# A change to a kernel

A Trainium2 kernel in Tile for eight cores. Each change is traced through the code before it is run; then its result is given, and at the end why.

## The inputs

From the reference program:

~~~python
kernel_name = 'mk_metaformer_d1_conv_nhwc256_r2_0e5ce5'
~~~

The reference program's inputs, by name, type and shape, before any split over the cores:

~~~text
x: bfloat16 [1, 192, 192, 128]
L0_conv_l_pair: bfloat16 [1, 192, 192, 128]
L0_conv_protein_pair: bfloat16 [1, 192, 192, 128]
L0_conv_inter_pair: bfloat16 [1, 192, 192, 128]
L0_conv_z_mask: bfloat16 [1, 192, 192]
L0_conv_ln_g: bfloat16 [128]
L0_conv_ln_b: bfloat16 [128]
L0_conv_lnc_g: bfloat16 [64]
L0_conv_lnc_b: bfloat16 [64]
L0_conv_Wg1: bfloat16 [128, 64]
L0_conv_bg1: bfloat16 [64]
L0_conv_Wg2: bfloat16 [128, 64]
L0_conv_bg2: bfloat16 [64]
L0_conv_Wg3: bfloat16 [128, 64]
L0_conv_bg3: bfloat16 [64]
L0_conv_W1: bfloat16 [128, 64]
L0_conv_b1: bfloat16 [64]
L0_conv_W2: bfloat16 [128, 64]
L0_conv_b2: bfloat16 [64]
L0_conv_W3: bfloat16 [128, 64]
L0_conv_b3: bfloat16 [64]
L0_conv_Wend: bfloat16 [128, 128]
L0_conv_bend: bfloat16 [128]
L0_conv_Wsum: bfloat16 [64, 128]
L0_conv_bsum: bfloat16 [128]
L0_ffn_Wr: bfloat16 [128, 8]
L0_ffn_br: bfloat16 [8]
L0_ffn_W1: bfloat16 [8, 128, 256]
L0_ffn_b1: bfloat16 [8, 256]
L0_ffn_W2: bfloat16 [8, 256, 128]
L0_ffn_b2: bfloat16 [8, 128]
L0_ffn_gamma: bfloat16 [128]
L0_ffn_beta: bfloat16 [128]
~~~

## The kernel

This version passes the check below. Parts that the changes do not touch are left out, as marked.

~~~python
import concourse.bass as bass
import concourse.tile as tile
from concourse import mybir
from concourse.libnrt import PhysicalAddress, logical_to_physical_core_id
from concourse.kernels.custom_comms.operand import get_peer_info
from concourse.masks import make_identity
A = mybir.ActivationFunctionType
ALU = mybir.AluOpType
AX = mybir.AxisListType
BF = mybir.dt.bfloat16
F32 = mybir.dt.float32
I32 = mybir.dt.int32
RG = [list(range(8))]
MAGIC = float(0x5F3759DF)
NTOK = 192 * 192
CAP = 5760.0
def input_shard_spec():
    s = ("core_a", "core_b", "hbm")
    return {
        "x": (None, s, None, None),
        "L0_conv_inter_pair": (None, s, None, None),
        "L0_conv_z_mask": (None, s, None),
        "L0_conv_l_pair": (None, None, s, None),
        "L0_conv_protein_pair": (None, None, s, None),
    }
def kernel(tc, ins, outs):
    nc = tc.nc
    V, S, P, T, SP = nc.vector, nc.scalar, nc.gpsimd, nc.tensor, nc.sync
# ... lines 29 to 33 left out
    ):
        wk = tc.sbuf_pool(name="work", bufs=2)
        wk_cm, wk = wk, wk.__enter__()
        sm_cm = tc.psum_pool(name="small", bufs=1)
        smp = sm_cm.__enter__()
        class _Tr:
            tile = staticmethod(lambda sh, dt, name, tag: smp.tile(sh, dt, name=name, tag=tag, bufs=2 if tag == "tr" else 1))
        class _St:
            tile = staticmethod(lambda sh, dt, name, tag: smp.tile(sh, dt, name=name, tag="st", bufs=1))
        trp, stp = _Tr, _St
        def mm(n=128, name="mm"):
            return mmp.tile([128, 2, 512], F32, name=name, tag="mm")
        ident = cst.tile([128, 128], BF, name="ident")
        make_identity(nc, ident[:])
        xv = ins["x"][:, :, :, :].rearrange("b r s c -> (b r s) c")
        ipv = ins["L0_conv_inter_pair"][:, :, :, :].rearrange("b r s c -> (b r s) c")
        ppv = ins["L0_conv_protein_pair"][:, :, :, :].rearrange("b i k c -> (b i) k c")
        lpv = ins["L0_conv_l_pair"][:, :, :, :].rearrange("b i k c -> (b i) k c")
        def load_row(v, u, nm):
            t = wk.tile([128, 2, 6, 128], BF, name=nm, tag="nat", bufs=4)
            SP.dma_start(
                out=t[:], in_=v[1536 * u:1536 * u + 1536, :].rearrange("(h p a) c -> p h a c", h=2, p=128)
            )
            return t
        def load_col(v, u, nm, perm):
            t = wk.tile([96, 2, 8, 128], BF, name=nm, tag="nat", bufs=4)
            if perm:
                for hi in range(2):
                    SP.dma_start(out=t[:, hi], in_=v[:, 8 * u:8 * u + 8, :].rearrange(
                        "(a h b) k c -> h a b k c", h=2, b=4)[hi])
                return t
            SP.dma_start(out=t[:], in_=v[:, 8 * u:8 * u + 8, :].rearrange("(i p) k c -> p i k c", p=96))
            return t
        x_nat = [load_row(xv, u, f"x_nat{u}") for u in range(3)]
        mrow = cst.tile([1, 24 * 192], BF, name="mrow")
        SP.dma_start(out=mrow[:], in_=ins["L0_conv_z_mask"][:, :, :].rearrange("b r s -> b (r s)"))
        mnat = cst.tile([24, 192], BF, name="mnat")
        SP.dma_start(out=mnat[:], in_=ins["L0_conv_z_mask"][:, :, :].rearrange("b r s -> (b r) s"))
        wraw = cst.tile([128, 512], BF, name="wraw")
        rows = cst.tile([1, 1408], BF, name="rows")
# ... lines 74 to 90 left out
        def row(n):
            o, w = offs[n]
            return rows[:, o:o + w]
        m_hc = big.tile([128, 3, 768], BF, name="m_hc", offset=49152)
# ... lines 95 to 99 left out
        wsraw = cst.tile([64, 128], BF, name="wsraw")
        S.dma_start(out=wsraw[:], in_=ins["L0_conv_Wsum"][:, :])
        cmat = cst.tile([128, 128], BF, name="cmat")
        V.tensor_scalar(cmat[:], ident[:], 1.0 / 128, None, ALU.subtract)
        cmat64 = cst.tile([64, 64], BF, name="cmat64")
        V.tensor_scalar(cmat64[:], ident[0:64, 0:64], 1.0 / 64, None, ALU.subtract)
        ones = cst.tile([8, 128], BF, name="ones")
        V.memset(ones[:], 1.0)
        inv = cst.tile([128, 1], BF, name="inv")
        V.memset(inv[:], 1.0 / 128)
        ind2 = cst.tile([128, 2], BF, name="ind2")
# ... lines 111 to 113 left out
        pc = stp.tile([128, 512], F32, name="pc", tag="st")
# ... lines 115 to 118 left out
        lncol = cst.tile([128, 4], F32, name="lncol")
        V.tensor_copy(lncol[:, 0:2], pc[:, 0:2])
        V.tensor_copy(lncol[0:64, 2:4], pc[0:64, 2:4])
        lnb = cst.tile([128, 2], BF, name="lnb")
        V.tensor_copy(lnb[:, 0:1], pc[:, 1:2])
        V.tensor_copy(lnb[0:64, 1:2], pc[0:64, 3:4])
        wscl = cst.tile([128, 512], BF, name="wscl")
# ... lines 126 to 128 left out
        wc = cst.tile([128, 512], BF, name="wc")
        S.copy(wc[:], pw[:, 0, :])
        pb = stp.tile([128, 512], F32, name="pb", tag="st")
# ... lines 132 to 141 left out
        colb = cst.tile([128, 8], F32, name="colb")
        V.tensor_copy(colb[:], pb[:, 0:8])
        pr = stp.tile([128, 512], F32, name="pr", tag="st")
# ... lines 145 to 147 left out
        row2 = cst.tile([1, 4, 128], BF, name="row2")
        for j in range(4):
            V.tensor_copy(row2[:, j, :], pr[0:1, 0:128])
        wss = cst.tile([64, 128], BF, name="wss")
        V.tensor_scalar(wss[:], wsraw[:], lncol[0:64, 2:3], None, ALU.mult)
        pws = stp.tile([128, 512], F32, name="pws", tag="st")
        for h in range(2):
            T.matmul(pws[64 * h:64 * h + 64, 0:128], cmat64[:], wss[:], start=True, stop=True)
        wsc = cst.tile([128, 128], BF, name="wsc")
        V.tensor_copy(wsc[:], pws[:, 0:128])
        def var_of(m, e2, n, pt, eps):
            m2 = wk.tile([128, 64], F32, name="nwm2", tag="nwm2", bufs=2)
            S.activation(m2[:pt, :n], m, A.Square)
            v = wk.tile([128, 64], F32, name="nwv", tag="nwv", bufs=3)
            V.scalar_tensor_tensor(v[:pt, :n], e2, eps, m2[:pt, :n], ALU.add, ALU.subtract)
            return v
        def newton(m, e2, n, pt, dst, eps, gain=1.0):
            rsqrt_of(var_of(m, e2, n, pt, eps), n, pt, dst, gain)
        def rsqrt_of(v, n, pt, dst, gain=1.0):
            y = wk.tile([128, 64], F32, name="nwy", tag="nwy", bufs=2)
            t = wk.tile([128, 64], F32, name="nwt", tag="nwt", bufs=2)
            w = wk.tile([128, 64], F32, name="nww", tag="nww", bufs=2)
            yi = y[:pt, :n].bitcast(I32)
            V.tensor_scalar(t[:pt, :n].bitcast(I32), v[:pt, :n].bitcast(I32), 1, None, ALU.logical_shift_right)
            V.tensor_scalar(yi, t[:pt, :n].bitcast(I32), -1.0, MAGIC, ALU.mult, ALU.add)
            V.scalar_tensor_tensor(t[:pt, :n], y[:pt, :n], 1.0, y[:pt, :n], ALU.mult, ALU.mult)
            V.tensor_tensor(t[:pt, :n], t[:pt, :n], v[:pt, :n], ALU.mult)
            V.tensor_scalar(w[:pt, :n], t[:pt, :n], 0.375 * gain, -1.25 * gain, ALU.mult, ALU.add)
            V.tensor_tensor(w[:pt, :n], w[:pt, :n], t[:pt, :n], ALU.mult)
            V.scalar_tensor_tensor(dst, w[:pt, :n], 1.875 * gain, y[:pt, :n], ALU.add, ALU.mult)
        GX = (1.0 + 1e-5) ** -0.5
        EX = 1e-11 / (1.0 + 1e-5)
        def bcast(rs, h, name):
            bc = trp.tile([128, 768], BF, name=name, tag="bc")
            for a in range(6):
                T.transpose(bc[:, 128 * a:128 * a + 128], rs[:, h, a:a + 1].to_broadcast([128, 128]), ident[:])
            return bc
        def stat_unit(st, u, tiles, pt, raw_t, sqeng):
            nt = len(tiles[0])
            raws = []
            for h in range(2):
                tr = trp.tile([128, 768], BF, name="tr", tag="tr")
                for a in range(nt):
                    T.transpose(tr[:, a * pt:(a + 1) * pt], tiles[h][a], ident[:pt, :pt])
                raw = raw_t(h)
                if pt == 128:
                    S.copy(raw.rearrange("p (t a) -> p t a", a=6), tr[:].rearrange("p (a t) -> p t a", a=6))
                else:
                    S.copy(raw, tr[:])
                sq = wk.tile([128, 768], BF, name="sq", tag="sq", bufs=3)
                (P if sqeng[h] == "p" else V).tensor_tensor(sq[:], raw, raw, ALU.mult)
                for a in range(6):
                    T.matmul(st[:, 12 * u + 6 * h + a, 0:1], raw[:, a * 128:(a + 1) * 128], inv[:], start=True, stop=True)
                    T.matmul(st[:, 12 * u + 6 * h + a, 1:2], sq[:, a * 128:(a + 1) * 128], inv[:], start=True, stop=True)
                raws.append(raw)
            return raws
        def rstd_of(st, eps, gain):
            rs = wk.tile([128, 6, 6], BF, name="rs", tag="rs", bufs=2)
            newton(st[:, :, 0], st[:, :, 1], 36, 128, rs[:].rearrange("p b a -> p (b a)"), eps, gain)
            return rs
        def scale_unit(raws, rs, u, xs):
            for h in range(2):
                bc = bcast(rs, 2 * u + h, "bc")
                V.tensor_tensor(xs[:, 768 * h:768 * h + 768], raws[h], bc[:], ALU.mult)
        def gate(xs, gi, vi, dst):
            G = mm(name="G")
            W = mm(name="Vv")
            for j in range(2):
                for h in range(2):
                    c0 = 768 * h + 384 * j
                    T.matmul(G[64 * h:64 * h + 64, j, 0:384], wc[:, 64 * gi:64 * gi + 64], xs[:, c0:c0 + 384],
                             start=True, stop=True)
            for j in range(2):
                for h in range(2):
                    c0 = 768 * h + 384 * j
                    T.matmul(W[64 * h:64 * h + 64, j, 0:384], wc[:, 64 * vi:64 * vi + 64], xs[:, c0:c0 + 384],
                             start=True, stop=True)
            sg = wk.tile([128, 2, 384], BF, name="sg", tag="sg", bufs=3)
            S.activation(sg[:], G[:, :, 0:384], A.Sigmoid, bias=colb[:, gi:gi + 1])
            V.scalar_tensor_tensor(dst.rearrange("p (j n) -> p j n", j=2), W[:, :, 0:384], colb[:, vi:vi + 1],
                                   sg[:], ALU.add, ALU.mult)
        d_ab1 = big.tile([96, 2, 8, 192], BF, name="d_ab1", offset=0)
        d_ab2 = big.tile([96, 2, 8, 192], BF, name="d_ab2", offset=6144)
        d_pp = big.tile([96, 2, 8, 192], BF, name="d_pp", offset=12288)
        d_lp = big.tile([96, 2, 8, 192], BF, name="d_lp", offset=18432)
        recv = big.tile([128, 12, 192], BF, name="recv", offset=73728)
        ssum = big.tile([9, 8], F32, name="ssum", offset=96768)
        shared = [d_ab1, d_ab2, d_pp, d_lp, recv, ssum]
        with tc.collective(replica_groups=RG, shared_outs=[t[:] for t in shared], sems=7) as cc:
            sems = cc.sems
            xraw = big.tile([128, 6, 768], BF, name="xraw", offset=78336)
            xs_x = big.tile([128, 24 * 192], BF, name="xs_x", offset=58368)
            s_ab1 = wk.tile([128, 3, 768], BF, name="s_ab1", tag="s_gate", bufs=2)
            s_ab2 = big.tile([96, 2, 8, 8, 24], BF, name="s_ab2", offset=24576)
            pm = stp.tile([128, 512], F32, name="pm", tag="st")
# ... lines 243 to 246 left out
            mask2 = cst.tile([96, 2, 24], BF, name="mask2")
            V.tensor_copy(mask2[:], pm[0:96, 0:48].rearrange("p (h r) -> p h r", h=2))
            def send_units(dst, src, u, sem):
                n = 0
                for h in range(2):
                    n += cc.remote_dma_broadcast_einops(
                        dst[32 * u:32 * u + 32, h],
                        src[64 * h:64 * h + 64, u].rearrange("c (k n) -> c k n", k=4),
                        remote_sem=sem, rearrange="R (S c) k n -> S (R k) c n")
                return n
            rawc = lambda h: wk.tile([128, 768], BF, name="rawc", tag="rawc", bufs=11)[:]
            def x_stat(st, u):
                nat = x_nat[u]
                return stat_unit(st, u, [[nat[:, h, a] for a in range(6)] for h in range(2)], 128,
                                 lambda h: xraw[:, 2 * u + h], "vp")
            def x_rest(u, raws, rs):
                scale_unit(raws, rs, u, xs_x[:, 1536 * u:1536 * u + 1536])
                ab1 = wk.tile([128, 768], BF, name="ab1", tag="ab1", bufs=2)
                gate(xs_x[:, 1536 * u:1536 * u + 1536], 0, 1, ab1[:])
                P.tensor_tensor(s_ab1[:, u], ab1[:], m_hc[:, u], ALU.mult)
                for hr in range(2):
                    r0 = 8 * u + 4 * hr
                    Q = mm(name="Q")
                    for h in range(2):
                        T.matmul(Q[0:96, h, :], ones[0:1, 0:96], row2[:].rearrange("o a b -> o (a b)"),
                                 start=True, stop=False)
                        for j in range(4):
                            lhs = xs_x[:, (r0 + j) * 192:(r0 + j + 1) * 192].rearrange(
                                "p (m h) -> p h m", h=2)[:, h]
                            T.matmul(Q[0:96, h, 128 * j:128 * j + 128], lhs, wc[:, 128:256],
                                     start=False, stop=j == 3)
                    Qv = Q[0:96].rearrange("p h (j g c) -> p h j g c", j=4, g=2)
                    sg2 = wk.tile([96, 2, 4, 64], BF, name="sg2", tag="sg2", bufs=2)
                    S.activation(sg2[:], Qv[:, :, :, 0, :], A.Sigmoid)
                    for h in range(2):
                        V.tensor_tensor(
                            s_ab2[:, h, :, :, 12 * hr + 4 * u:12 * hr + 4 * u + 4].rearrange("p s c r -> p r s c"),
                            Qv[:, h, :, 1, :].rearrange("p j (s c) -> p j s c", s=8),
                            sg2[:, h].rearrange("p j (s c) -> p j s c", s=8), ALU.mult)
                if u == 2:
                    tot = 0
                    for u2 in range(3):
                        tot += send_units(d_ab1, s_ab1, u2, sems[0])
                    cc.wait_inc(sems[0], tot, acquire=[d_ab1[:]])
                    s_ab2m = big.tile([96, 2, 8, 8 * 24], BF, name="s_ab2m", offset=30720)
                    for h in range(2):
                        P.tensor_tensor(
                            s_ab2m[:, h].rearrange("p s (c r) -> p (s c) r", r=24),
                            s_ab2[:, h].rearrange("p s c r -> p (s c) r"),
                            mask2[:, h:h + 1, :].to_broadcast([96, 64, 24]), ALU.mult)
                    n = cc.remote_dma_broadcast_einops(d_ab2[:], s_ab2m[:], remote_sem=sems[1],
                                                       rearrange="R p h S f -> S p h R f")
                    cc.wait_inc(sems[1], n, acquire=[d_ab2[:]])
            sg_t = {}
            def c_stat(v, nm, st, u):
                if u == 0:
                    sg_t[nm] = wk.tile([128, 3, 768], BF, name="s_" + nm, tag="s_gate", bufs=2)
                nat = load_col(v, u, f"{nm}_nat{u}", nm == "pp")
                return stat_unit(st, u, [[nat[:, i2, 4 * h + k if nm == "pp" else 2 * k + h] for k in range(4)
                                   for i2 in range(2)] for h in range(2)], 96, rawc, "vp")
            def c_rest(nm, gi, vi, dst, sem, u, raws, rs):
                xs = wk.tile([128, 1536], BF, name="xs_" + nm, tag="xs_c", bufs=2)
                scale_unit(raws, rs, u, xs[:])
                gate(xs, gi, vi, sg_t[nm][:, u])
                if u == 2:
                    tot = 0
                    if nm == "pp":
                        for u2 in range(3):
                            tot += send_units(dst, sg_t[nm], u2, sem)
                    else:
                        for h in range(2):
                            tot += cc.remote_dma_broadcast_einops(
                                dst[:, h], sg_t[nm][64 * h:64 * h + 64].rearrange("c u (k n) -> c (u k) n", k=4),
                                remote_sem=sem, rearrange="R (S c) k n -> S (R k) c n")
                    cc.wait_inc(sem, tot, acquire=[dst[:]])
            abip = big.tile([128, 3, 768], BF, name="abip", offset=67584)
            gm = big.tile([128, 6, 768], BF, name="gm", offset=87552)
            def ip_stat(st, u):
                nat = load_row(ipv, u, f"ip_nat{u}")
                return stat_unit(st, u, [[nat[:, h, a] for a in range(6)] for h in range(2)], 128, rawc, "vp")
            def ip_rest(u, raws, rs):
                xs_ip = wk.tile([128, 1536], BF, name="xs_ip", tag="xs_c", bufs=2)
                scale_unit(raws, rs, u, xs_ip[:])
                gip = wk.tile([128, 768], BF, name="gip", tag="gip", bufs=2)
                gate(xs_ip, 0, 1, gip[:])
                P.tensor_tensor(abip[:, u], ab3m[u][:], gip[:], ALU.mult)
            ab3m = {}
            def x_late(u):
                ab3 = wk.tile([128, 768], BF, name="ab3", tag="ab1", bufs=2)
                gate(xs_x[:, 1536 * u:1536 * u + 1536], 4, 5, ab3[:])
                ab3m[u] = wk.tile([128, 768], BF, name="ab3m", tag="ab3m", bufs=3)
                P.tensor_tensor(ab3m[u][:], ab3[:], m_hc[:, u], ALU.mult)
                for h in range(2):
                    b = 2 * u + h
                    E = mm(name="E")
                    for j in range(2):
                        c0 = 768 * b + 384 * j
                        T.matmul(E[:, j, 0:384], wc[:, 384:512], xs_x[:, c0:c0 + 384], start=True, stop=True)
                    S.activation(gm[:, b].rearrange("p (j n) -> p j n", j=2), E[:, :, 0:384], A.Sigmoid,
                                 bias=colb[:, 6:7])
            tensors = [
                (x_stat, x_rest, EX, GX),
                (lambda st, u: c_stat(lpv, "lp", st, u), lambda *a: c_rest("lp", 0, 1, d_lp, sems[3], *a), 1e-5, 1.0),
                (lambda st, u: c_stat(ppv, "pp", st, u), lambda *a: c_rest("pp", 2, 3, d_pp, sems[2], *a), 1e-5, 1.0),
                (ip_stat, ip_rest, 1e-5, 1.0),
            ]
            prev = None
            for stat, rest, eps, gain in tensors:
                st = stp.tile([128, 36, 2], F32, name="st", tag="st")
                raws = []
                for u in range(3):
                    raws.append(stat(st, u))
                    if prev:
                        prev[0](u, prev[1][u], prev[2])
                prev = (rest, raws, rstd_of(st, eps, gain))
            e_ab2 = big.tile([96, 2, 16, 96], BF, name="e_ab2", offset=36864)
# ... lines 363 to 365 left out
            for u in range(3):
                x_late(u)
            for u in range(3):
                prev[0](u, prev[1][u], prev[2])
            blk = big.tile([96, 2, 8, 192], BF, name="blk", offset=43008)
            for hi in range(2):
                for cg in range(2):
                    B = mm(name="B")
# ... lines 374 to 394 left out
            pmt = stp.tile([128, 512], F32, name="pmt", tag="st")
# ... lines 396 to 399 left out
            mtok = cst.tile([128, 6, 6], BF, name="mtok")
            V.tensor_copy(mtok[:].rearrange("p b a -> p (b a)"), pmt[:, 0:36])
            w1raw = big.tile([128, 8, 256], BF, name="w1raw", offset=97280)
            SP.dma_start(out=w1raw[:], in_=ins["L0_ffn_W1"][:, :, :].rearrange("e d f -> d e f"))
            w2raw = big.tile([128, 8, 2, 128], BF, name="w2raw", offset=101376)
            SP.dma_start(out=w2raw[:], in_=ins["L0_ffn_W2"][:, :, :].rearrange("e (h f) d -> f e h d", h=2))
            b1raw = cst.tile([16, 128], BF, name="b1raw")
            SP.dma_start(out=b1raw[:], in_=ins["L0_ffn_b1"][:, :].rearrange("e (h f) -> (e h) f", h=2))
            b2raw = cst.tile([8, 128], BF, name="b2raw")
            SP.dma_start(out=b2raw[:], in_=ins["L0_ffn_b2"][:, :])
            wr_raw = cst.tile([128, 9], BF, name="wr_raw")
            SP.dma_start(out=wr_raw[:, 0:8], in_=ins["L0_ffn_Wr"][:, :])
            V.memset(wr_raw[:, 8:9], 1.0 / 128)
            neg = cst.tile([128, 9], BF, name="neg")
            V.memset(neg[:], 0.0)
            V.memset(neg[:, 8:9], -1.0)
            tie = cst.tile([128, 8], F32, name="tie")
            P.iota(tie[:], pattern=[[1, 8]], base=0, channel_multiplier=0, allow_small_or_imprecise_dtypes=True)
            V.tensor_scalar(tie[:], tie[:], 2.0 ** -26, None, ALU.mult)
            w1c = big.tile([128, 8 * 256], BF, name="w1c", offset=105472)
# ... lines 420 to 425 left out
            w2mean = cst.tile([128, 16], F32, name="w2mean")
            V.tensor_reduce(w2mean[:], w2raw[:].rearrange("p e h d -> p (e h) d"), AX.X, ALU.add)
            V.tensor_scalar(w2mean[:], w2mean[:], 1.0 / 128, None, ALU.mult)
            w2c = big.tile([128, 16, 128], BF, name="w2c", offset=109568)
            P.tensor_tensor(w2c[:], w2raw[:].rearrange("p e h d -> p (e h) d"),
                            w2mean[:].unsqueeze(2).to_broadcast([128, 16, 128]), ALU.subtract)
            b2m = cst.tile([8, 1], F32, name="b2m")
            V.tensor_reduce(b2m[:], b2raw[:], AX.X, ALU.add)
            V.tensor_scalar(b2m[:], b2m[:], 1.0 / 128, None, ALU.mult)
            b2c = cst.tile([8, 3, 128], BF, name="b2c")
            for j in range(3):
                V.tensor_scalar(b2c[:, j], b2raw[:], b2m[:, 0:1], None, ALU.subtract)
            pw1 = stp.tile([128, 512], F32, name="pw1", tag="st")
# ... lines 439 to 443 left out
            b1c = cst.tile([128, 16], F32, name="b1c")
            V.tensor_copy(b1c[:], pw1[:, 0:16])
            rmat = cst.tile([9, 8], F32, name="rmat")
            V.tensor_scalar(rmat[:], pw1[0:9, 16:24], 1.0 / NTOK, None, ALU.mult)
            gammaB = cst.tile([128, 128], BF, name="gammaB")
            V.tensor_copy(gammaB[:], pw1[:, 128:256])
            brB = cst.tile([128, 8], F32, name="brB")
            V.tensor_copy(brB[:], pw1[:, 256:264])
            beta3 = cst.tile([1, 3, 128], BF, name="beta3")
# ... lines 453 to 457 left out
            pbr = stp.tile([128, 512], F32, name="pbr", tag="st")
# ... lines 459 to 461 left out
            bsrow = cst.tile([1, 128], BF, name="bsrow")
            V.tensor_copy(bsrow[:], pbr[0:1, 0:128])
            x1, xs1, x1b = [None] * 6, [None] * 6, [None] * 6
            lgt = stp.tile([128, 512], F32, name="lgt", tag="lgt")
            for u in range(3):
                Bs = wk.tile([128, 768], BF, name="Bs", tag="Bs", bufs=3)
                V.tensor_tensor(Bs[:], recv[:, 4 * u:4 * u + 4].rearrange("p i j -> p (i j)"), abip[:, u], ALU.add)
                Bq = wk.tile([128, 768], BF, name="Bq", tag="sq", bufs=3)
                S.activation(Bq[:], Bs[:], A.Square)
                st = trp.tile([128, 2, 6, 2], F32, name="stb", tag="tr")
# ... lines 472 to 474 left out
                rb = wk.tile([128, 6, 2], F32, name="rb", tag="rb", bufs=2)
                newton(st[:, 0], st[:, 1], 12, 128, rb[:], 1e-5)
                rbm = wk.tile([128, 6, 2], BF, name="rbm", tag="rbm", bufs=2)
                V.tensor_tensor(rbm[:], rb[:], mtok[:, 2 * u:2 * u + 2].rearrange("p h a -> p a h"), ALU.mult)
                bc = trp.tile([128, 768], BF, name="bcb", tag="bc")
# ... lines 480 to 483 left out
                Bn = wk.tile([128, 768], BF, name="Bn", tag="Bn", bufs=2)
                V.tensor_tensor(Bn[:], Bs[:], bc[:], ALU.mult)
                st2 = trp.tile([128, 2, 6, 2], F32, name="st2", tag="tr")
                for h in range(2):
# ... lines 488 to 494 left out
                    t1 = wk.tile([128, 768], BF, name="t1", tag="t1", bufs=3)
                    S.copy(t1[:].rearrange("p (j n) -> p j n", j=2), P2[:, :, 0:384])
                    tmp = wk.tile([128, 768], BF, name="tmp", tag="tmp", bufs=2)
                    V.tensor_tensor(tmp[:], t1[:], gm[:, b], ALU.mult)
                    x1[b] = wk.tile([128, 768], BF, name=f"x1_{b}", bufs=1)
                    V.tensor_tensor(x1[b][:], tmp[:], xraw[:, b], ALU.add)
                    sq1 = wk.tile([128, 768], BF, name="sq1", tag="sq", bufs=3)
# ... lines 502 to 505 left out
                r1 = wk.tile([128, 2, 6], BF, name="r1", tag="rs", bufs=3)
                newton(st2[:, :, :, 0], st2[:, :, :, 1], 12, 128, r1[:], 1e-5)
                for h in range(2):
                    b = 2 * u + h
                    bc1 = bcast(r1, h, "bc1")
                    xs1[b] = wk.tile([128, 768], BF, name=f"xs1_{b}", bufs=1)
# ... lines 512 to 515 left out
            lsum = cst.tile([9, 1], F32, name="lsum")
# ... lines 517 to 519 left out
            warm = cst.tile([9, 1], F32, name="warm")
            S.activation(warm[:], lsum[:], A.Exp, scale=0.0)
            for b in range(6):
# ... lines 523 to 529 left out
                x1b[b] = wk.tile([128, 768], BF, name=f"x1b{b}", bufs=1)
                S.copy(x1b[b][:].rearrange("p (j n) -> p j n", j=2), Xp[:, :, 0:384])
            stot = cst.tile([9, 1], F32, name="stot")
            V.tensor_reduce(stot[:], ssum[:], AX.X, ALU.add)
            lg = stp.tile([128, 8], F32, name="lg", tag="st")
            T.matmul(lg[:], stot[:].to_broadcast([9, 128]), rmat[:], start=True, stop=True)
            sm = cst.tile([128, 64], F32, name="sm")
# ... lines 537 to 539 left out
            def softmax_of(src, dst, k):
                mxx = cst.tile([128, 1], F32, name=f"mxx{k}")
                V.tensor_reduce(mxx[:], src, AX.X, ALU.max, negate=True)
                ss = cst.tile([128, 2], F32, name=f"ss{k}")
                S.activation(dst, src, A.Exp, bias=mxx[:], accum_out=ss[:, 0:1])
                V.reciprocal(ss[:, 1:2], ss[:, 0:1])
                V.tensor_scalar(dst, dst, ss[:, 1:2], None, ALU.mult)
# ... lines 547 to 556 left out
            idx = cst.tile([128, 8], mybir.dt.uint32, name="idx")
            V.max_index(out=idx[:], in_max=mx8, in_values=rw)
            tw = cst.tile([128, 8], F32, name="tw")
# ... lines 560 to 567 left out
            w1s = cst.tile([128, 2, 256], BF, name="w1s")
            w2s = cst.tile([128, 2, 256], BF, name="w2s")
            b1s = cst.tile([128, 2, 2], F32, name="b1s")
# ... lines 571 to 577 left out
            iot = cst.tile([8, 1], F32, name="iot")
            P.iota(iot[:], pattern=[[0, 1]], base=0, channel_multiplier=1, allow_small_or_imprecise_dtypes=True)
            idf = cst.tile([128, 2], F32, name="idf")
            V.tensor_copy(idf[:], idx[:, 0:2])
            wd2 = cst.tile([8, 2], F32, name="wd2")
            for k in range(2):
                V.tensor_scalar(wd2[:, k:k + 1], iot[:], idf[0:8, k:k + 1], tw[0:8, 2 + k:3 + k], ALU.is_equal, ALU.mult)
            wd = cst.tile([8, 1], BF, name="wd")
# ... lines 586 to 590 left out
            for b in range(6):
                hT = []
                for f in range(4):
                    H = mm(name="H")
# ... lines 595 to 597 left out
                    ht = wk.tile([128, 768], BF, name=f"ht{f}", tag=f"ht{f}", bufs=2)
# ... lines 599 to 601 left out
                U = up.tile([128, 2, 512], F32, name="U", tag="U")
# ... lines 603 to 615 left out
                s6 = wk.tile([128, 6, 6], F32, name="s6", tag="s6", bufs=2)
                for q in range(6):
                    V.bn_stats(s6[:, q], U[:, q // 3, (q % 3) * 128:(q % 3) * 128 + 128])
                d = wk.tile([128, 64], F32, name="dd", tag="dd", bufs=2)
# ... lines 620 to 622 left out
                v = wk.tile([128, 64], F32, name="nwv", tag="nwv", bufs=3)
                V.scalar_tensor_tensor(v[:, 0:6], d[:, 12:18], 1.0 / 128, d[:, 6:12], ALU.mult, ALU.add)
                rf = wk.tile([128, 6], F32, name="rf", tag="rf", bufs=2)
                rsqrt_of(v, 6, 128, rf[:])
                z = wk.tile([128, 768], BF, name="z", tag="z", bufs=2)
# ... lines 628 to 630 left out
                o_t = big.tile([128, 768], BF, name=f"ot{b}", offset=78336 + 1536 * b)
# ... lines 632 to 634 left out
        alls = [big.tile([128, 8, 768], BF, name=f"all{k}", offset=12288 * k) for k in range(6)]
# ... lines 636 to 642 left out
                def core(q):
                    return PhysicalAddress.from_phys(logical_to_physical_core_id(t0 + q, arm.node_id_4),
                                                     node_id=arm.node_id_4)
# ... lines 646 to 663 left out
~~~

## The check

Each version is built for the chip and then run in the instruction-level simulator with its race detector on. The run must end, and the outputs must be finite and agree with the reference within bounds. A version can fail by a data race, a semaphore race, a deadlock, NaN or inf, wrong values, a read of memory that it has not written, or a refusal by the build. The simulator fills memory that was never written with NaN and refuses most reads of bytes that still belong to an earlier tile. Tile gives a tile its slot at its first write; tiles of one tag take their slots in the order in which the code first writes them, while other ready work may be reordered; a deadlock over slots is found when the kernel is built.

## Change 1, to the kernel above

~~~diff
--- before.py
+++ after.py
@@ -69,7 +69,7 @@
         SP.dma_start(out=mrow[:], in_=ins["L0_conv_z_mask"][:, :, :].rearrange("b r s -> b (r s)"))
         mnat = cst.tile([24, 192], BF, name="mnat")
         SP.dma_start(out=mnat[:], in_=ins["L0_conv_z_mask"][:, :, :].rearrange("b r s -> (b r) s"))
-        wraw = cst.tile([128, 512], BF, name="wraw")
+        wraw = big.tile([128, 512], BF, name="wraw", offset=53760)
         rows = cst.tile([1, 1408], BF, name="rows")
         offs = {}
         pos = 0
@@ -122,7 +122,7 @@
         lnb = cst.tile([128, 2], BF, name="lnb")
         V.tensor_copy(lnb[:, 0:1], pc[:, 1:2])
         V.tensor_copy(lnb[0:64, 1:2], pc[0:64, 3:4])
-        wscl = cst.tile([128, 512], BF, name="wscl")
+        wscl = big.tile([128, 512], BF, name="wscl", offset=54784)
         V.tensor_scalar(wscl[:], wraw[:], lncol[:, 0:1], None, ALU.mult)
         pw = mm(name="pw")
         T.matmul(pw[:, 0, :], cmat[:], wscl[:], start=True, stop=True)
@@ -145,7 +145,7 @@
         o2 = offs["L0_conv_bg2"][0]
         T.matmul(pr[0:1, 0:128], lnb[:, 0:1], wraw[:, 128:256], start=True, stop=False)
         T.matmul(pr[0:1, 0:128], ones[0:1, 0:1], rows[:, o2:o2 + 128], start=False, stop=True)
-        row2 = cst.tile([1, 4, 128], BF, name="row2")
+        row2 = big.tile([1, 4, 128], BF, name="row2", offset=55808)
         for j in range(4):
             V.tensor_copy(row2[:, j, :], pr[0:1, 0:128])
         wss = cst.tile([64, 128], BF, name="wss")
@@ -161,20 +161,33 @@
             v = wk.tile([128, 64], F32, name="nwv", tag="nwv", bufs=3)
             V.scalar_tensor_tensor(v[:pt, :n], e2, eps, m2[:pt, :n], ALU.add, ALU.subtract)
             return v
+        def newton_steps(m, e2, n, dst, eps, gain=1.0):
+            m2 = wk.tile([128, 64], F32, name="nwm2", tag="nwm2", bufs=2)[:, :n]
+            v = wk.tile([128, 64], F32, name="nwv", tag="nwv", bufs=3)[:, :n]
+            y = wk.tile([128, 64], F32, name="nwy", tag="nwy", bufs=2)[:, :n]
+            t = wk.tile([128, 64], F32, name="nwt", tag="nwt", bufs=2)[:, :n]
+            w = wk.tile([128, 64], F32, name="nww", tag="nww", bufs=2)[:, :n]
+            return [
+                lambda: S.activation(m2, m, A.Square),
+                lambda: V.scalar_tensor_tensor(v, e2, eps, m2, ALU.add, ALU.subtract),
+            ] + rsqrt_steps(v, y, t, w, dst, gain)
+        def rsqrt_steps(v, y, t, w, dst, gain=1.0):
+            return [
+                lambda: V.tensor_scalar(t.bitcast(I32), v.bitcast(I32), 1, None, ALU.logical_shift_right),
+                lambda: V.tensor_scalar(y.bitcast(I32), t.bitcast(I32), -1.0, MAGIC, ALU.mult, ALU.add),
+                lambda: V.scalar_tensor_tensor(t, y, 1.0, y, ALU.mult, ALU.mult),
+                lambda: V.tensor_tensor(t, t, v, ALU.mult),
+                lambda: V.tensor_scalar(w, t, 0.375 * gain, -1.25 * gain, ALU.mult, ALU.add),
+                lambda: V.tensor_tensor(w, w, t, ALU.mult),
+                lambda: V.scalar_tensor_tensor(dst, w, 1.875 * gain, y, ALU.add, ALU.mult),
+            ]
         def newton(m, e2, n, pt, dst, eps, gain=1.0):
-            rsqrt_of(var_of(m, e2, n, pt, eps), n, pt, dst, gain)
+            for f in newton_steps(m, e2, n, dst, eps, gain):
+                f()
         def rsqrt_of(v, n, pt, dst, gain=1.0):
-            y = wk.tile([128, 64], F32, name="nwy", tag="nwy", bufs=2)
-            t = wk.tile([128, 64], F32, name="nwt", tag="nwt", bufs=2)
-            w = wk.tile([128, 64], F32, name="nww", tag="nww", bufs=2)
-            yi = y[:pt, :n].bitcast(I32)
-            V.tensor_scalar(t[:pt, :n].bitcast(I32), v[:pt, :n].bitcast(I32), 1, None, ALU.logical_shift_right)
-            V.tensor_scalar(yi, t[:pt, :n].bitcast(I32), -1.0, MAGIC, ALU.mult, ALU.add)
-            V.scalar_tensor_tensor(t[:pt, :n], y[:pt, :n], 1.0, y[:pt, :n], ALU.mult, ALU.mult)
-            V.tensor_tensor(t[:pt, :n], t[:pt, :n], v[:pt, :n], ALU.mult)
-            V.tensor_scalar(w[:pt, :n], t[:pt, :n], 0.375 * gain, -1.25 * gain, ALU.mult, ALU.add)
-            V.tensor_tensor(w[:pt, :n], w[:pt, :n], t[:pt, :n], ALU.mult)
-            V.scalar_tensor_tensor(dst, w[:pt, :n], 1.875 * gain, y[:pt, :n], ALU.add, ALU.mult)
+            y, t, w = [wk.tile([128, 64], F32, name=k, tag=k, bufs=2)[:, :n] for k in ("nwy", "nwt", "nww")]
+            for f in rsqrt_steps(v[:, :n], y, t, w, dst, gain):
+                f()
         GX = (1.0 + 1e-5) ** -0.5
         EX = 1e-11 / (1.0 + 1e-5)
         def bcast(rs, h, name):
@@ -182,33 +195,10 @@
             for a in range(6):
                 T.transpose(bc[:, 128 * a:128 * a + 128], rs[:, h, a:a + 1].to_broadcast([128, 128]), ident[:])
             return bc
-        def stat_unit(st, u, tiles, pt, raw_t, sqeng):
-            nt = len(tiles[0])
-            raws = []
-            for h in range(2):
-                tr = trp.tile([128, 768], BF, name="tr", tag="tr")
-                for a in range(nt):
-                    T.transpose(tr[:, a * pt:(a + 1) * pt], tiles[h][a], ident[:pt, :pt])
-                raw = raw_t(h)
-                if pt == 128:
-                    S.copy(raw.rearrange("p (t a) -> p t a", a=6), tr[:].rearrange("p (a t) -> p t a", a=6))
-                else:
-                    S.copy(raw, tr[:])
-                sq = wk.tile([128, 768], BF, name="sq", tag="sq", bufs=3)
-                (P if sqeng[h] == "p" else V).tensor_tensor(sq[:], raw, raw, ALU.mult)
-                for a in range(6):
-                    T.matmul(st[:, 12 * u + 6 * h + a, 0:1], raw[:, a * 128:(a + 1) * 128], inv[:], start=True, stop=True)
-                    T.matmul(st[:, 12 * u + 6 * h + a, 1:2], sq[:, a * 128:(a + 1) * 128], inv[:], start=True, stop=True)
-                raws.append(raw)
-            return raws
-        def rstd_of(st, eps, gain):
-            rs = wk.tile([128, 6, 6], BF, name="rs", tag="rs", bufs=2)
-            newton(st[:, :, 0], st[:, :, 1], 36, 128, rs[:].rearrange("p b a -> p (b a)"), eps, gain)
-            return rs
-        def scale_unit(raws, rs, u, xs):
-            for h in range(2):
-                bc = bcast(rs, 2 * u + h, "bc")
-                V.tensor_tensor(xs[:, 768 * h:768 * h + 768], raws[h], bc[:], ALU.mult)
+        queue = []
+        def main_op():
+            if queue:
+                queue.pop(0)()
         def gate(xs, gi, vi, dst):
             G = mm(name="G")
             W = mm(name="Vv")
@@ -226,6 +216,7 @@
             S.activation(sg[:], G[:, :, 0:384], A.Sigmoid, bias=colb[:, gi:gi + 1])
             V.scalar_tensor_tensor(dst.rearrange("p (j n) -> p j n", j=2), W[:, :, 0:384], colb[:, vi:vi + 1],
                                    sg[:], ALU.add, ALU.mult)
+            main_op()
         d_ab1 = big.tile([96, 2, 8, 192], BF, name="d_ab1", offset=0)
         d_ab2 = big.tile([96, 2, 8, 192], BF, name="d_ab2", offset=6144)
         d_pp = big.tile([96, 2, 8, 192], BF, name="d_pp", offset=12288)
@@ -246,6 +237,70 @@
                          ident[0:24, 0:24].rearrange("p (u h k) -> p h u k", u=3, h=2), start=True, stop=True)
             mask2 = cst.tile([96, 2, 24], BF, name="mask2")
             V.tensor_copy(mask2[:], pm[0:96, 0:48].rearrange("p (h r) -> p h r", h=2))
+            abip = big.tile([128, 3, 768], BF, name="abip", offset=67584)
+            gm = big.tile([128, 6, 768], BF, name="gm", offset=87552)
+            s_g = {"ab1": s_ab1}
+            nats, raws, rss, xss, sts, items, later = {}, {}, {}, {}, {}, [], []
+            def load(t, u):
+                if t == 0:
+                    return x_nat[u]
+                if t == 3:
+                    return load_row(ipv, u, f"ip_nat{u}")
+                return load_col((lpv, ppv)[t - 1], u, f"nat{t}_{u}", t == 2)
+            def stage_a(i):
+                t, u, h = i // 6, i % 6 // 2, i % 2
+                if h == 0:
+                    nats[t, u] = load(t, u)
+                nat = nats[t, u]
+                tr = trp.tile([128, 768], BF, name="tr", tag="tr")
+                if t in (0, 3):
+                    tiles, pt = [nat[:, h, a] for a in range(6)], 128
+                else:
+                    tiles, pt = [nat[:, i2, 4 * h + k if t == 2 else 2 * k + h] for k in range(4) for i2 in range(2)], 96
+                for a, tl in enumerate(tiles):
+                    T.transpose(tr[:, a * pt:(a + 1) * pt], tl, ident[:pt, :pt])
+                raw = xraw[:, 2 * u + h] if t == 0 else wk.tile([128, 768], BF, name="rawc", tag="rawc", bufs=12)[:]
+                raws[i] = raw
+                if pt == 128:
+                    S.copy(raw.rearrange("p (t a) -> p t a", a=6), tr[:].rearrange("p (a t) -> p t a", a=6))
+                else:
+                    S.copy(raw, tr[:])
+            sqs = {}
+            def stage_sq(i):
+                sqs[i] = wk.tile([128, 768], BF, name="sq", tag="sq", bufs=4)
+                if i >= 9 and i % 2:
+                    P.tensor_tensor(sqs[i][:], raws[i], raws[i], ALU.mult)
+                else:
+                    V.tensor_tensor(sqs[i][:], raws[i], raws[i], ALU.mult)
+                    main_op()
+            def stage_st(i):
+                t = i // 6
+                if i % 6 == 0:
+                    sts[t] = stp.tile([128, 36, 2], F32, name="st", tag="st")
+                for a in range(6):
+                    c = 6 * (i % 6) + a
+                    T.matmul(sts[t][:, c, 0:1], raws[i][:, a * 128:(a + 1) * 128], inv[:], start=True, stop=True)
+                    T.matmul(sts[t][:, c, 1:2], sqs[i][:, a * 128:(a + 1) * 128], inv[:], start=True, stop=True)
+                if i % 6 == 5:
+                    rss[t] = wk.tile([128, 6, 6], BF, name="rs", tag="rs", bufs=2)
+                    steps = newton_steps(sts[t][:, :, 0], sts[t][:, :, 1], 36,
+                                         rss[t][:].rearrange("p b a -> p (b a)"),
+                                         EX if t == 0 else 1e-5, GX if t == 0 else 1.0)
+                    steps[0]()
+                    steps[1]()
+                    queue.extend(steps[2:])
+            def stage_b(i):
+                t, u, h = i // 6, i % 6 // 2, i % 2
+                while i % 6 == 0 and queue:
+                    main_op()
+                if h == 0:
+                    xss[t, u] = (xs_x[:, 1536 * u:1536 * u + 1536] if t == 0 else
+                                 wk.tile([128, 1536], BF, name="xs", tag="xs_c", bufs=2)[:])
+                bc = bcast(rss[t], 2 * u + h, "bc")
+                V.tensor_tensor(xss[t, u][:, 768 * h:768 * h + 768], raws[i], bc[:], ALU.mult)
+                main_op()
+                if h == 1:
+                    items.extend(stage_c(t, u))
             def send_units(dst, src, u, sem):
                 n = 0
                 for h in range(2):
@@ -254,40 +309,35 @@
                         src[64 * h:64 * h + 64, u].rearrange("c (k n) -> c k n", k=4),
                         remote_sem=sem, rearrange="R (S c) k n -> S (R k) c n")
                 return n
-            rawc = lambda h: wk.tile([128, 768], BF, name="rawc", tag="rawc", bufs=11)[:]
-            def x_stat(st, u):
-                nat = x_nat[u]
-                return stat_unit(st, u, [[nat[:, h, a] for a in range(6)] for h in range(2)], 128,
-                                 lambda h: xraw[:, 2 * u + h], "vp")
-            def x_rest(u, raws, rs):
-                scale_unit(raws, rs, u, xs_x[:, 1536 * u:1536 * u + 1536])
+            tot = {1: 0, 2: 0, 0: 0}
+            def g_ab1(u):
                 ab1 = wk.tile([128, 768], BF, name="ab1", tag="ab1", bufs=2)
-                gate(xs_x[:, 1536 * u:1536 * u + 1536], 0, 1, ab1[:])
-                P.tensor_tensor(s_ab1[:, u], ab1[:], m_hc[:, u], ALU.mult)
-                for hr in range(2):
-                    r0 = 8 * u + 4 * hr
-                    Q = mm(name="Q")
-                    for h in range(2):
-                        T.matmul(Q[0:96, h, :], ones[0:1, 0:96], row2[:].rearrange("o a b -> o (a b)"),
-                                 start=True, stop=False)
-                        for j in range(4):
-                            lhs = xs_x[:, (r0 + j) * 192:(r0 + j + 1) * 192].rearrange(
-                                "p (m h) -> p h m", h=2)[:, h]
-                            T.matmul(Q[0:96, h, 128 * j:128 * j + 128], lhs, wc[:, 128:256],
-                                     start=False, stop=j == 3)
-                    Qv = Q[0:96].rearrange("p h (j g c) -> p h j g c", j=4, g=2)
-                    sg2 = wk.tile([96, 2, 4, 64], BF, name="sg2", tag="sg2", bufs=2)
-                    S.activation(sg2[:], Qv[:, :, :, 0, :], A.Sigmoid)
-                    for h in range(2):
-                        V.tensor_tensor(
-                            s_ab2[:, h, :, :, 12 * hr + 4 * u:12 * hr + 4 * u + 4].rearrange("p s c r -> p r s c"),
-                            Qv[:, h, :, 1, :].rearrange("p j (s c) -> p j s c", s=8),
-                            sg2[:, h].rearrange("p j (s c) -> p j s c", s=8), ALU.mult)
-                if u == 2:
-                    tot = 0
-                    for u2 in range(3):
-                        tot += send_units(d_ab1, s_ab1, u2, sems[0])
-                    cc.wait_inc(sems[0], tot, acquire=[d_ab1[:]])
+                gate(xss[0, u], 0, 1, ab1[:])
+                def mask():
+                    P.tensor_tensor(s_ab1[:, u], ab1[:], m_hc[:, u], ALU.mult)
+                    tot[0] += send_units(d_ab1, s_ab1, u, sems[0])
+                    if u == 2:
+                        cc.wait_inc(sems[0], tot[0], acquire=[d_ab1[:]])
+                later.append(mask)
+            def g_ab2(u, hr):
+                r0 = 8 * u + 4 * hr
+                Q = mm(name="Q")
+                for h in range(2):
+                    T.matmul(Q[0:96, h, :], ones[0:1, 0:96], row2[:].rearrange("o a b -> o (a b)"),
+                             start=True, stop=False)
+                    for j in range(4):
+                        lhs = xs_x[:, (r0 + j) * 192:(r0 + j + 1) * 192].rearrange("p (m h) -> p h m", h=2)[:, h]
+                        T.matmul(Q[0:96, h, 128 * j:128 * j + 128], lhs, wc[:, 128:256], start=False, stop=j == 3)
+                Qv = Q[0:96].rearrange("p h (j g c) -> p h j g c", j=4, g=2)
+                sg2 = wk.tile([96, 2, 4, 64], BF, name="sg2", tag="sg2", bufs=2)
+                S.activation(sg2[:], Qv[:, :, :, 0, :], A.Sigmoid)
+                for h in range(2):
+                    V.tensor_tensor(
+                        s_ab2[:, h, :, :, 12 * hr + 4 * u:12 * hr + 4 * u + 4].rearrange("p s c r -> p r s c"),
+                        Qv[:, h, :, 1, :].rearrange("p j (s c) -> p j s c", s=8),
+                        sg2[:, h].rearrange("p j (s c) -> p j s c", s=8), ALU.mult)
+                    main_op()
+                def send():
                     s_ab2m = big.tile([96, 2, 8, 8 * 24], BF, name="s_ab2m", offset=30720)
                     for h in range(2):
                         P.tensor_tensor(
@@ -297,76 +347,72 @@
                     n = cc.remote_dma_broadcast_einops(d_ab2[:], s_ab2m[:], remote_sem=sems[1],
                                                        rearrange="R p h S f -> S p h R f")
                     cc.wait_inc(sems[1], n, acquire=[d_ab2[:]])
-            sg_t = {}
-            def c_stat(v, nm, st, u):
+                if u == 2 and hr == 1:
+                    later.append(send)
+            def g_col(t, u):
                 if u == 0:
-                    sg_t[nm] = wk.tile([128, 3, 768], BF, name="s_" + nm, tag="s_gate", bufs=2)
-                nat = load_col(v, u, f"{nm}_nat{u}", nm == "pp")
-                return stat_unit(st, u, [[nat[:, i2, 4 * h + k if nm == "pp" else 2 * k + h] for k in range(4)
-                                   for i2 in range(2)] for h in range(2)], 96, rawc, "vp")
-            def c_rest(nm, gi, vi, dst, sem, u, raws, rs):
-                xs = wk.tile([128, 1536], BF, name="xs_" + nm, tag="xs_c", bufs=2)
-                scale_unit(raws, rs, u, xs[:])
-                gate(xs, gi, vi, sg_t[nm][:, u])
-                if u == 2:
-                    tot = 0
-                    if nm == "pp":
-                        for u2 in range(3):
-                            tot += send_units(dst, sg_t[nm], u2, sem)
-                    else:
+                    s_g[t] = wk.tile([128, 3, 768], BF, name=f"s_c{t}", tag="s_gate", bufs=2)
+                dst, sem = (d_lp, sems[3]) if t == 1 else (d_pp, sems[2])
+                gate(xss[t, u], 0 if t == 1 else 2, 1 if t == 1 else 3, s_g[t][:, u])
+                def send():
+                    if t == 2:
+                        tot[t] += send_units(dst, s_g[t], u, sem)
+                    elif u == 2:
                         for h in range(2):
-                            tot += cc.remote_dma_broadcast_einops(
-                                dst[:, h], sg_t[nm][64 * h:64 * h + 64].rearrange("c u (k n) -> c (u k) n", k=4),
+                            tot[t] += cc.remote_dma_broadcast_einops(
+                                dst[:, h], s_g[t][64 * h:64 * h + 64].rearrange("c u (k n) -> c (u k) n", k=4),
                                 remote_sem=sem, rearrange="R (S c) k n -> S (R k) c n")
-                    cc.wait_inc(sem, tot, acquire=[dst[:]])
-            abip = big.tile([128, 3, 768], BF, name="abip", offset=67584)
-            gm = big.tile([128, 6, 768], BF, name="gm", offset=87552)
-            def ip_stat(st, u):
-                nat = load_row(ipv, u, f"ip_nat{u}")
-                return stat_unit(st, u, [[nat[:, h, a] for a in range(6)] for h in range(2)], 128, rawc, "vp")
-            def ip_rest(u, raws, rs):
-                xs_ip = wk.tile([128, 1536], BF, name="xs_ip", tag="xs_c", bufs=2)
-                scale_unit(raws, rs, u, xs_ip[:])
+                    if u == 2:
+                        cc.wait_inc(sem, tot[t], acquire=[dst[:]])
+                later.append(send)
+            def g_ab3(u):
+                ab3 = wk.tile([128, 768], BF, name="ab3", tag="ab1", bufs=2)
+                gate(xss[0, u], 4, 5, ab3[:])
+                later.append(lambda: P.tensor_tensor(abip[:, u], ab3[:], m_hc[:, u], ALU.mult))
+            def g_ip(u):
                 gip = wk.tile([128, 768], BF, name="gip", tag="gip", bufs=2)
-                gate(xs_ip, 0, 1, gip[:])
-                P.tensor_tensor(abip[:, u], ab3m[u][:], gip[:], ALU.mult)
-            ab3m = {}
-            def x_late(u):
-                ab3 = wk.tile([128, 768], BF, name="ab3", tag="ab1", bufs=2)
-                gate(xs_x[:, 1536 * u:1536 * u + 1536], 4, 5, ab3[:])
-                ab3m[u] = wk.tile([128, 768], BF, name="ab3m", tag="ab3m", bufs=3)
-                P.tensor_tensor(ab3m[u][:], ab3[:], m_hc[:, u], ALU.mult)
-                for h in range(2):
-                    b = 2 * u + h
-                    E = mm(name="E")
-                    for j in range(2):
-                        c0 = 768 * b + 384 * j
-                        T.matmul(E[:, j, 0:384], wc[:, 384:512], xs_x[:, c0:c0 + 384], start=True, stop=True)
-                    S.activation(gm[:, b].rearrange("p (j n) -> p j n", j=2), E[:, :, 0:384], A.Sigmoid,
-                                 bias=colb[:, 6:7])
-            tensors = [
-                (x_stat, x_rest, EX, GX),
-                (lambda st, u: c_stat(lpv, "lp", st, u), lambda *a: c_rest("lp", 0, 1, d_lp, sems[3], *a), 1e-5, 1.0),
-                (lambda st, u: c_stat(ppv, "pp", st, u), lambda *a: c_rest("pp", 2, 3, d_pp, sems[2], *a), 1e-5, 1.0),
-                (ip_stat, ip_rest, 1e-5, 1.0),
-            ]
-            prev = None
-            for stat, rest, eps, gain in tensors:
-                st = stp.tile([128, 36, 2], F32, name="st", tag="st")
-                raws = []
-                for u in range(3):
-                    raws.append(stat(st, u))
-                    if prev:
-                        prev[0](u, prev[1][u], prev[2])
-                prev = (rest, raws, rstd_of(st, eps, gain))
+                gate(xss[3, u], 0, 1, gip[:])
+                later.append(lambda: P.tensor_tensor(abip[:, u], abip[:, u], gip[:], ALU.mult))
+            def g_e(b):
+                E = mm(name="E")
+                for j in range(2):
+                    c0 = 768 * b + 384 * j
+                    T.matmul(E[:, j, 0:384], wc[:, 384:512], xs_x[:, c0:c0 + 384], start=True, stop=True)
+                S.activation(gm[:, b].rearrange("p (j n) -> p j n", j=2), E[:, :, 0:384], A.Sigmoid,
+                             bias=colb[:, 6:7])
+            def stage_c(t, u):
+                if t == 0:
+                    return [lambda: g_ab1(u), lambda: g_ab2(u, 0), lambda: g_ab2(u, 1)]
+                if t == 3:
+                    return [lambda: g_ip(u)]
+                return [lambda: g_col(t, u)]
+            idle = [f for u in range(3) for f in
+                    (lambda u=u: g_ab3(u), lambda u=u: g_e(2 * u), lambda u=u: g_e(2 * u + 1))]
+            LAG = 11
+            ET = mybir.EngineType
+            with tc.manual_schedule(engines={ET.PE, ET.Activation, ET.DVE, ET.Pool}):
+                i = 0
+                while i < 24 + LAG or items or idle or later or queue:
+                    now, later = later, []
+                    if i < 24:
+                        stage_a(i)
+                    for f in now:
+                        f()
+                    if items:
+                        items.pop(0)()
+                    elif idle and (0, 2) in xss and i > LAG + 8:
+                        idle.pop(0)()
+                    if 0 <= i - LAG < 24:
+                        stage_b(i - LAG)
+                    if i < 24:
+                        stage_sq(i)
+                    if 0 <= i - 2 < 24:
+                        stage_st(i - 2)
+                    i += 1
             e_ab2 = big.tile([96, 2, 16, 96], BF, name="e_ab2", offset=36864)
             for h in range(2):
                 P.tensor_copy(e_ab2[:, h].rearrange("p f (q m) -> p f q m", q=8),
                               d_ab2[:, h].rearrange("p q (f m) -> p f q m", f=16))
-            for u in range(3):
-                x_late(u)
-            for u in range(3):
-                prev[0](u, prev[1][u], prev[2])
             blk = big.tile([96, 2, 8, 192], BF, name="blk", offset=43008)
             for hi in range(2):
                 for cg in range(2):
@@ -473,7 +519,8 @@
                     T.matmul(st[:, 0, a, :], Bs[:, 128 * a:128 * a + 128], ind2[:], start=True, stop=True)
                     T.matmul(st[:, 1, a, :], Bq[:, 128 * a:128 * a + 128], ind2[:], start=True, stop=True)
                 rb = wk.tile([128, 6, 2], F32, name="rb", tag="rb", bufs=2)
-                newton(st[:, 0], st[:, 1], 12, 128, rb[:], 1e-5)
+                newton(st[:, 0].rearrange("p a h -> p (a h)"), st[:, 1].rearrange("p a h -> p (a h)"), 12, 128,
+                       rb[:].rearrange("p a h -> p (a h)"), 1e-5)
                 rbm = wk.tile([128, 6, 2], BF, name="rbm", tag="rbm", bufs=2)
                 V.tensor_tensor(rbm[:], rb[:], mtok[:, 2 * u:2 * u + 2].rearrange("p h a -> p a h"), ALU.mult)
                 bc = trp.tile([128, 768], BF, name="bcb", tag="bc")
@@ -504,7 +551,8 @@
                         T.matmul(st2[:, h, a, 0:1], x1[b][:, 128 * a:128 * a + 128], inv[:], start=True, stop=True)
                         T.matmul(st2[:, h, a, 1:2], sq1[:, 128 * a:128 * a + 128], inv[:], start=True, stop=True)
                 r1 = wk.tile([128, 2, 6], BF, name="r1", tag="rs", bufs=3)
-                newton(st2[:, :, :, 0], st2[:, :, :, 1], 12, 128, r1[:], 1e-5)
+                newton(st2[:].rearrange("p h a s -> p (h a) s")[:, :, 0], st2[:].rearrange("p h a s -> p (h a) s")[:, :, 1], 12, 128,
+                       r1[:].rearrange("p h a -> p (h a)"), 1e-5)
                 for h in range(2):
                     b = 2 * u + h
                     bc1 = bcast(r1, h, "bc1")
~~~

### Trace

1. The hunks, in order.
 - (a) `wraw`, `wscl` and `row2` move from `cst` to `big` at 53760, 54784 and 55808.
 - (b) `newton` and `rsqrt_of` become lists of steps. Tags nwm2, nwv, nwy, nwt, nww.
 - (c) `stat_unit`, `rstd_of` and `scale_unit` go. `queue` and `main_op` come, and `gate` calls `main_op`.
 - (d) `abip` (67584) and `gm` are declared earlier. Stages a, sq, st and b are new. `rawc` goes from 11 to 12 bufs, `sq` from 3 to 4.
 - (e) `x_rest`, `c_rest`, `ip_rest` and `x_late` become `g_ab1`, `g_ab2`, `g_col`, `g_ab3`, `g_ip` and `g_e`. Sends are deferred through `later`, and `ab3m` goes.
 - (f) A loop under `tc.manual_schedule` replaces the `tensors` loop, with LAG 11.
 - (g) The later `newton` calls flatten their operands.

2. (a) Do the offsets collide? `m_hc` takes 3*768*2 = 4608 bytes from 49152, ending at 53760. `wraw` ends at 54784, `wscl` at 55808 and `row2` at 56832. `xs_x` starts at 58368. Among printed tiles only the late `alls` (k=4, 49152 to 61440) lies over them, and it likewise lies over `m_hc`. `cst` loses 3072 bytes. `work` gains 2*1536 and loses 3*1536 with `ab3m`. No growth; closed.

3. (b) Does the step list change the arithmetic or its operands? Step 0 squares `m` into `m2`, step 1 forms `v`, and seven more follow in the old order. With n=36, `m2` is [128,36] and `sts[t][:, :, 0]` is [128,36]. In (g), `st[:, 0]` [128,6,2] flattens to 12 columns, and `st2` to (h a) = 12, matching `r1`. GpSimd is given no PSUM operand. The closures bind arguments of their own function, so late binding does no harm here.

4. (c, d) Is `rss[t]` complete before `stage_b` reads it? `stage_st(5)` runs at i=7 and queues seven steps. `stage_b(6t)` begins with `while i % 6 == 0 and queue: main_op()`, which drains them first. For t=3, `stage_st(23)` is at i=25 and `stage_b(18)` at i=29. Closed by that while.

5. Do the rings hold?
 - `rawc`: at trip i the live indices are i-11 to i, twelve tiles. `raw(i)` replaces `raw(i-12)`, last read by `stage_b(i-12)` at trip i-1.
 - `sq`: read two trips after its write, so three are live of four.
 - PSUM tag "st", one buffer: `sts[t]` is filled over trips 6t+2 to 6t+7 and read by steps 0 and 1 at 6t+7. The next first write is at 6t+8. `pm` was copied to `mask2` earlier.
 - `rs`, two buffers: the last step for t=2 comes after `stage_b(5)` at i=16. Closed.

6. (e, f) The item list, run by hand. Within a trip the order is `stage_a`, the `now` list, one item or one idle entry, `stage_b`, `stage_sq`, `stage_st`.
 - i=12: `stage_b(1)` adds ab1(0), ab2(0,0), ab2(0,1), popped at 13, 14, 15.
 - i=14 and i=16 add the sets for u=1 and u=2, popped at 16 to 18 and 19 to 21.
 - i=18, 20, 22 add col(1,0), col(1,1), col(1,2), popped at 22, 23, 24.
 - i=24 adds col(2,0), popped at 25.
 - i=26: the list is empty, so an idle entry may run (26 > 19 and `(0, 2) in xss`).

7. Does tag `xs_c`, two buffers, deadlock? `xs(1,0)` is written at 17 and 18, `xs(1,1)` at 19 and 20. `stage_b(10)` at i=21 first writes `xs(1,2)`, which needs `xs(1,0)` free. The readers of `xs(1,0)` are the gate matmuls of col(1,0), at i=22, later in the code. So the DVE multiply of trip 21 waits on PE work of trip 22.

8. Can PE reach that work? Its intervening instructions are `bcast` for 10 (its `bc` slot is freed by the multiply of trip 20), `stage_st(19)` (`sq` 19 made by Pool) and the transposes of `stage_a(22)` (a `tr` slot freed by the ACT copy for 20). The ACT copy for `raw(22)` waits on `raw(10)`, hence on the blocked multiply, but the gate matmuls do not read it. The prior `Q` tile is read by DVE in trip 21 ahead of the blocked multiply. The printed lines give no cycle provided engines run separate ordered streams, as the Trainium skill's architecture page says of the five engines. The depth of `mm` is left out. Later, `xs(2,0)` is first written at 23 after col(1,1), and `xs(2,1)` at 25 after col(1,2). No cycle is shown, only a forward wait.

9. Is `abip[:, u]` written before it is read? The writer is in `g_ab3`: `later.append(lambda: P.tensor_tensor(abip[:, u], ab3[:], m_hc[:, u], ALU.mult))`. The reader is in `g_ip`: `P.tensor_tensor(abip[:, u], abip[:, u], gip[:], ALU.mult)`, in place. Idle order: ab3(0), e(0), e(1), ab3(1), e(2), e(3), ab3(2), e(4), e(5). Continuing:
 - i=26 idle ab3(0); `stage_b(15)` adds col(2,1). Pool writes `abip[:,0]` at 27.
 - 27 col(2,1). 28 idle e(0), adds col(2,2). 29 col(2,2).
 - 30 idle e(1); `stage_b(19)` adds ip(0). 31 ip(0), multiplied at 32: after the write.
 - 32 idle ab3(1); `stage_b(21)` adds ip(1). Write at 33. 33 ip(1), multiplied at 34: after the write.
 - 34 idle e(2); `stage_b(23)` adds ip(2).
 - 35 pops ip(2), because `if items` precedes `elif idle`. Its multiply goes to `later` and runs at 36.
 - 36 idle e(3). 37 idle ab3(2). 38 writes `abip[:,2]`.

10. Could another line have written `abip[:,2]` before trip 36? The old writer, `P.tensor_tensor(abip[:, u], ab3m[u][:], gip[:], ALU.mult)`, is deleted. `abip` covers 67584 to 72192, `xs_x` ends at 67584 and `recv` starts at 73728, so no printed earlier tile supplies those bytes. Both instructions are on Pool inside the manual schedule that lists Pool, so the multiply stays ahead of the write. It reads 768 columns that nothing wrote. Two trips later the plain mask product overwrites them, so the result would also lack the `gip` factor for u=2.

11. Remaining sends: `tot[0]` accumulates over u=0, 1, 2 and its wait is issued at u=2; `tot[2]` does the same, and `tot[1]` sends once at u=2. The totals agree with the waits. `later` is rebound in `kernel`, and the closures see the current list.

12. Weighing: the forward wait of steps 7 and 8 shows no cycle. The premature read of `abip[:,2]` is certain. The forecast is a read of never-written memory, with NaN as its nearest other label and a missing factor behind it.

Verdict before the run: it reads memory that it has not written, or goes out of bounds (chance of passing: 4 in 100).

### Result

The version read memory that it had not written, or went out of bounds.

~~~text
concourse.bass_interp.WorkerFailure: Worker process crashed during simulation: 1 (exit code 1), 5 (exit code 1), 6 (exit code 1), 8 (exit code 1)
Worker 1 raised RuntimeError: Attempt to read data for sbuf tensor abip_246 (id: 40) accessed memory that's uninitialized
(The other workers' errors are in this exception's `raised`, and on stderr.)
~~~

## Trying a fix

Steps 9 and 10 found this fault. Worker 1's uninitialized tensor `abip_246` is `abip`: the u=2 multiply of trip 36 reads it before the write of trip 38. The repair must issue all three `g_ab3` first; reordering `idle` does so without touching the loop.

~~~diff
--- before.py
+++ after.py
@@ -387,6 +387,6 @@
                     return [lambda: g_ip(u)]
                 return [lambda: g_col(t, u)]
-            idle = [f for u in range(3) for f in
-                    (lambda u=u: g_ab3(u), lambda u=u: g_e(2 * u), lambda u=u: g_e(2 * u + 1))]
+            idle = ([lambda u=u: g_ab3(u) for u in range(3)] +
+                    [lambda b=b: g_e(b) for b in range(6)])
             LAG = 11
             ET = mybir.EngineType
~~~

Idle trips 26, 28 and 30 now take the three `g_ab3`, so Pool writes `abip` at 27, 29 and 31, before the multiplies of 32, 34 and 36. The six `g_e` follow from 32 to 39. Each `ab1` buffer is freed a trip after its gate, and the `queue` steps still end before `stage_b(18)`. No tile or byte is added. The remaining risk is a fault in the sends or the tail that the crash hid. Chance of passing: 87 in 100.

The patched version passed the check.

The run confirms that the reordered `idle` passes the check; the patched version was not run on a chip. The patch cures the fault. "must issue all three `g_ab3` first" is too strong: each `g_ab3(u)` need only precede its `g_ip(u)`, and `g_e(0)` could stay between the first two. Given up is the interleaving of `g_e` with `g_ab3`.

## Why change 1 failed

The deciding rule is in the loop: an `idle` entry runs only when `items` is empty, because `if items` precedes `elif idle`. The trip of a first write therefore follows from its place in `idle` together with the trips that `items` leaves free, and must be compared with the trip of the update that comes from `items`. Before the change, `x_late` for all u stood ahead of the `ip_rest` calls and protected these lines.

A chip would be harmed (not run): both instructions are on Pool in that order, and the later write leaves `abip[:,2]` without the `gip` factor.

The trace in hindsight. The forecast was right, and by the real cause. Step 9 decided it by running the item list against the idle list, and step 10 removed other writers; both hold when recounted. The patched version settles the doubt in steps 7 and 8: it keeps the same `xs_c`, `rawc` and LAG lines and builds and runs, so the forward wait closes no cycle. Step 8 rested on the left-out depth of `mm` and on the model of ordered engine streams. Step 2's space finding rested on printed tiles only; the patched version adds no tile and passes. No second fault showed.

To carry over. When a loop fills spare trips from a low-priority list, and the write of a tile moves to that list while a reader of the tile, such as an in-place update, comes from a preferred one, run both lists to the last index and compare trips.
